# Input normalisation stage: clamp shared between VectorE and GpSimd, with the square root and row tails re-ordered around the next batch

A Trainium2 kernel in raw Bass, reviewed for correctness before it was run.

## The reference

~~~python
import numpy as np
import jax
import jax.numpy as jnp
def _softmax(x, axis=-1):
    return jax.nn.softmax(x, axis=axis)
def _gelu(x):
    return jax.nn.gelu(x, approximate=True)
def _silu(x):
    return jax.nn.silu(x)
def _sigmoid(x):
    return jax.nn.sigmoid(x)
def _layernorm(x, axis=-1, eps=1e-05):
    m = jnp.mean(x, axis=axis, keepdims=True)
    v = jnp.var(x, axis=axis, keepdims=True)
    return (x - m) / jnp.sqrt(v + eps)
def _scatter_add(tgt, idx, src, axis=0):
    return tgt.at[idx].add(src)
def _segment_sum(src, seg, n):
    return jax.ops.segment_sum(src, seg, n)
kernel_name = 'mk_prb_d1_jaxref_r4_3f738c'
def setup_inputs(seed: int=0):
    np.random.seed(seed)
    _w = jnp.asarray
    def _L0_attn_setup():
        import jax, jax.numpy as jnp
        import numpy as np
        HIDDEN = 1024
        N_HEADS = 32
        N_KV_HEADS = 8
        HEAD_DIM = HIDDEN // N_HEADS
        N_REP = N_HEADS // N_KV_HEADS
        KV_DIM = N_KV_HEADS * HEAD_DIM
        def _kaiming_uniform(key, out_f, in_f):
            bound = 1.0 / np.sqrt(in_f)
            return jax.random.uniform(key, (out_f, in_f), jnp.float32, -bound, bound)
        def bitnet_linear(x, weight, scale_param):
            s = jnp.maximum(jnp.mean(jnp.abs(weight), axis=1), 1e-08)
            binary_w = jnp.sign(weight / s[:, None])
            y = jnp.einsum('bsi,oi->bso', x, binary_w)
            y = y * (s * scale_param)[None, None, :]
            return jnp.nan_to_num(y, nan=0.0, posinf=1000000.0, neginf=-1000000.0)
        key = jax.random.key(seed)
        ks = jax.random.split(key, 5)
        return {'hidden_states': jax.random.normal(ks[0], (1, 512, HIDDEN), jnp.float32), 'q_weight': _kaiming_uniform(ks[1], HIDDEN, HIDDEN), 'q_scale': jnp.ones((HIDDEN,), jnp.float32), 'k_weight': _kaiming_uniform(ks[2], KV_DIM, HIDDEN), 'k_scale': jnp.ones((KV_DIM,), jnp.float32), 'v_weight': _kaiming_uniform(ks[3], KV_DIM, HIDDEN), 'v_scale': jnp.ones((KV_DIM,), jnp.float32), 'o_weight': _kaiming_uniform(ks[4], HIDDEN, HIDDEN), 'o_scale': jnp.ones((HIDDEN,), jnp.float32)}
    _L0_attn_in = _L0_attn_setup()
    def _L0_ffn_setup():
        import jax, jax.numpy as jnp
        import numpy as np
        GROUP_SIZE = 128
        def dequantize(imatrix, scales, zeros, group_size, out_dtype):
            rs = jnp.repeat(scales, group_size, axis=0)
            rz = jnp.repeat(zeros, group_size, axis=0)
            return ((imatrix.astype(rs.dtype) - rz.astype(rs.dtype)) * rs).astype(out_dtype)
        key = jax.random.key(seed)
        ks = jax.random.split(key, 10)
        H, I, G = (1024, 3584, GROUP_SIZE)
        B, S = (4, 512)
        x = jax.random.normal(ks[0], (B, S, H), dtype=jnp.float32)
        gate_w = jax.random.randint(ks[1], (H, I), 0, 16, dtype=jnp.int32)
        gate_z = jax.random.randint(ks[2], (H // G, I), 0, 16, dtype=jnp.int32)
        gate_s = jax.random.uniform(ks[3], (H // G, I), dtype=jnp.float32) * 0.01
        up_w = jax.random.randint(ks[4], (H, I), 0, 16, dtype=jnp.int32)
        up_z = jax.random.randint(ks[5], (H // G, I), 0, 16, dtype=jnp.int32)
        up_s = jax.random.uniform(ks[6], (H // G, I), dtype=jnp.float32) * 0.01
        down_w = jax.random.randint(ks[7], (I, H), 0, 16, dtype=jnp.int32)
        down_z = jax.random.randint(ks[8], (I // G, H), 0, 16, dtype=jnp.int32)
        down_s = jax.random.uniform(ks[9], (I // G, H), dtype=jnp.float32) * 0.01
        return {'x': x, 'gate_w': gate_w, 'gate_z': gate_z, 'gate_s': gate_s, 'up_w': up_w, 'up_z': up_z, 'up_s': up_s, 'down_w': down_w, 'down_z': down_z, 'down_s': down_s}
    _L0_ffn_in = _L0_ffn_setup()
    _d = {'L0_attn_hidden_states': _L0_attn_in['hidden_states'], 'L0_attn_q_weight': _L0_attn_in['q_weight'], 'L0_attn_q_scale': _L0_attn_in['q_scale'], 'L0_attn_k_weight': _L0_attn_in['k_weight'], 'L0_attn_k_scale': _L0_attn_in['k_scale'], 'L0_attn_v_weight': _L0_attn_in['v_weight'], 'L0_attn_v_scale': _L0_attn_in['v_scale'], 'L0_attn_o_weight': _L0_attn_in['o_weight'], 'L0_attn_o_scale': _L0_attn_in['o_scale'], 'L0_ffn_gate_w': _L0_ffn_in['gate_w'], 'L0_ffn_gate_z': _L0_ffn_in['gate_z'], 'L0_ffn_gate_s': _L0_ffn_in['gate_s'], 'L0_ffn_up_w': _L0_ffn_in['up_w'], 'L0_ffn_up_z': _L0_ffn_in['up_z'], 'L0_ffn_up_s': _L0_ffn_in['up_s'], 'L0_ffn_down_w': _L0_ffn_in['down_w'], 'L0_ffn_down_z': _L0_ffn_in['down_z'], 'L0_ffn_down_s': _L0_ffn_in['down_s']}
    _x0 = _d['L0_attn_hidden_states']
    _d['L0_attn_hidden_states'] = jax.random.normal(jax.random.fold_in(jax.random.key(seed), 1), (2, 1024, 1024), dtype=_x0.dtype)
    del _x0
    return _d
def reference(L0_attn_hidden_states, L0_attn_q_weight, L0_attn_q_scale, L0_attn_k_weight, L0_attn_k_scale, L0_attn_v_weight, L0_attn_v_scale, L0_attn_o_weight, L0_attn_o_scale, L0_ffn_gate_w, L0_ffn_gate_z, L0_ffn_gate_s, L0_ffn_up_w, L0_ffn_up_z, L0_ffn_up_s, L0_ffn_down_w, L0_ffn_down_z, L0_ffn_down_s):
    def _L0_attn_ref(hidden_states, q_weight, q_scale, k_weight, k_scale, v_weight, v_scale, o_weight, o_scale):
        import jax, jax.numpy as jnp
        import numpy as np
        HIDDEN = 1024
        N_HEADS = 32
        N_KV_HEADS = 8
        HEAD_DIM = HIDDEN // N_HEADS
        N_REP = N_HEADS // N_KV_HEADS
        KV_DIM = N_KV_HEADS * HEAD_DIM
        def _kaiming_uniform(key, out_f, in_f):
            bound = 1.0 / np.sqrt(in_f)
            return jax.random.uniform(key, (out_f, in_f), jnp.float32, -bound, bound)
        def bitnet_linear(x, weight, scale_param):
            s = jnp.maximum(jnp.mean(jnp.abs(weight), axis=1), 1e-08)
            binary_w = jnp.sign(weight / s[:, None])
            y = jnp.einsum('bsi,oi->bso', x, binary_w)
            y = y * (s * scale_param)[None, None, :]
            return jnp.nan_to_num(y, nan=0.0, posinf=1000000.0, neginf=-1000000.0)
        b, s, _ = hidden_states.shape
        q = bitnet_linear(hidden_states, q_weight, q_scale)
        k = bitnet_linear(hidden_states, k_weight, k_scale)
        v = bitnet_linear(hidden_states, v_weight, v_scale)
        q = q.reshape(b, s, N_HEADS, HEAD_DIM).transpose(0, 2, 1, 3)
        k = k.reshape(b, s, N_KV_HEADS, HEAD_DIM).transpose(0, 2, 1, 3)
        v = v.reshape(b, s, N_KV_HEADS, HEAD_DIM).transpose(0, 2, 1, 3)
        k = jnp.repeat(k, N_REP, axis=1)
        v = jnp.repeat(v, N_REP, axis=1)
        scores = jnp.einsum('bhqd,bhkd->bhqk', q, k) / np.sqrt(HEAD_DIM)
        attn = jax.nn.softmax(scores, axis=-1)
        out = jnp.einsum('bhqk,bhkd->bhqd', attn, v)
        out = out.transpose(0, 2, 1, 3).reshape(b, s, HIDDEN)
        return bitnet_linear(out, o_weight, o_scale)
    def _L0_ffn_ref(x, gate_w, gate_z, gate_s, up_w, up_z, up_s, down_w, down_z, down_s):
        import jax, jax.numpy as jnp
        import numpy as np
        GROUP_SIZE = 128
        def dequantize(imatrix, scales, zeros, group_size, out_dtype):
            rs = jnp.repeat(scales, group_size, axis=0)
            rz = jnp.repeat(zeros, group_size, axis=0)
            return ((imatrix.astype(rs.dtype) - rz.astype(rs.dtype)) * rs).astype(out_dtype)
        dt = x.dtype
        gate_proj = dequantize(gate_w, gate_s, gate_z, GROUP_SIZE, dt)
        up_proj = dequantize(up_w, up_s, up_z, GROUP_SIZE, dt)
        down_proj = dequantize(down_w, down_s, down_z, GROUP_SIZE, dt)
        gate = jax.nn.silu(jnp.dot(x, gate_proj))
        up = jnp.dot(x, up_proj)
        return jnp.dot(gate * up, down_proj)
    x = L0_attn_hidden_states
    xn = _layernorm(x, axis=-1)
    x = x + _L0_attn_ref(xn, L0_attn_q_weight, L0_attn_q_scale, L0_attn_k_weight, L0_attn_k_scale, L0_attn_v_weight, L0_attn_v_scale, L0_attn_o_weight, L0_attn_o_scale) + _L0_ffn_ref(xn, L0_ffn_gate_w, L0_ffn_gate_z, L0_ffn_gate_s, L0_ffn_up_w, L0_ffn_up_z, L0_ffn_up_s, L0_ffn_down_w, L0_ffn_down_z, L0_ffn_down_s)
    return x
_drawn_inputs = setup_inputs
def setup_inputs(seed=0):
    import zlib
    import numpy as np
    out = dict(_drawn_inputs(seed))
    spreads = {'L0_attn_q_scale': (1.0, 0.6),
     'L0_attn_k_scale': (1.0, 0.6),
     'L0_attn_v_scale': (1.0, 0.6),
     'L0_attn_o_scale': (1.0, 0.6)}
    factors = {'L0_attn_q_weight': 8.0,
     'L0_attn_k_weight': 8.0,
     'L0_attn_v_weight': 8.0,
     'L0_attn_o_weight': 8.0}
    for name, (base, spread) in spreads.items():
        noise = np.random.default_rng([zlib.crc32(name.encode()), seed]).standard_normal(out[name].shape)
        drawn = base * np.exp(spread * noise) if base else spread * noise
        out[name] = jnp.asarray(drawn.astype(out[name].dtype))
    for name, factor in factors.items():
        out[name] = (out[name] * factor).astype(out[name].dtype)
    return out
~~~

## The kernel before

This version passed the check below.

Parts that the change does not touch are left out, as marked.

~~~python
import concourse.bass as bass
from concourse import mybir
from contextlib import ExitStack
P = 128
T, H = 2048, 1024
S = 1024
KT = H // P
I = 3584
IT = I // P
PAIRS = IT // 2
D = 32
FQ, FK = 8, 2
NC = T // 512
NX = T // P
EPS = 1e-5
FMAX = 3.4028234663852886e38
XS = 256.0
QB = 4096.0
MU = 16384.0
HEADS_BODY, STEPS_BODY = 16, 128
LEAD_S = 20
RMAX = bass.bass_isa.ReduceOp.max
# ... lines 23 to 34 left out
def layer_kernel(nc, x, wq, sq, wk, sk, wv, sv, wo, so, gw, gz, gs, uw, uz, us, dw, dz, ds, out, zscr, wscr):
    f32, f16, i32 = mybir.dt.float32, mybir.dt.float16, mybir.dt.int32
    ALU = mybir.AluOpType
    ACT = mybir.ActivationFunctionType
    AX = mybir.AxisListType.X
    add, sub, mult, amin, amax, iseq = ALU.add, ALU.subtract, ALU.mult, ALU.min, ALU.max, ALU.is_equal
    ctx = ExitStack()
    with ctx:
        def sb(name, shape, dt=f32):
            return ctx.enter_context(nc.sbuf_tensor(name, shape, dt))
        def sem(name):
            return ctx.enter_context(nc.semaphore(name))
# ... lines 47 to 49 left out
        def view(zone, kb, words, dt=f32):
            v = zone[:, kb * 256:kb * 256 + words]
            return v if dt == f32 else v.bitcast(dt)
        xs = view(zone_a, 0, 16384).rearrange("p (n c) -> p n c", n=NX)
        znat = view(zone_b, 12, 3072, i32)[0:IT, :]
        zf16 = view(zone_b, 24, 1536, f16)[0:IT, :]
        bn = view(zone_b, 30, NX * 12).rearrange("p (n c) -> p n c", n=NX)
        wT = view(zone_b, 32, 6144, f16).rearrange("p (k c) -> p k c", k=KT)
        hst = view(zone_b, 56, 1024, f16).rearrange("p (n c) -> p n c", n=2)
# ... lines 59 to 89 left out
        hT = [view(zone_b, 48, 2048, f16).rearrange("p (c h n) -> p c h n", c=NC, h=2),
              view(zone_a, 32 + 24, 2048, f16).rearrange("p (c h n) -> p c h n", c=NC, h=2)]
        wf = view(zone_b, 56, 3072, f16).rearrange("p (u m c) -> p u m c", u=2, m=3)
        xin = view(zone_a, 32, 4096).rearrange("p (n c) -> p n c", n=4)
        fo = view(zone_a, 48, 4096).rearrange("p (n c) -> p n c", n=4)
        id32 = sb("id32", [P, P])
        id16 = sb("id16", [P, P], f16)
        zone_c = sb("zone_c", [P, 750])
        zst = zone_c[:, 0:512].bitcast(f16).rearrange("p (n c) -> p n c", n=2)
        mrow = zone_c[:, 512:640].bitcast(f16).rearrange("p (n c) -> p n c", n=2)
        tab = zone_c[:, 0:IT * 17].rearrange("p (t c) -> p t c", t=IT)
        dtab = zone_c[:, IT * 17:IT * 25].rearrange("p (t c) -> p t c", t=IT)
        sm = sb("sm", [P, 274])
        def cols(a, n):
            return sm[:, a:a + n]
        ssum, spar, cc = cols(0, 20), cols(20, 20), cols(40, 20)
        mv = cols(60, 32).rearrange("p (n c) -> p n c", n=NX)
        ve, sd_, rs, t4 = cols(92, 4), cols(96, 4), cols(100, 4), cols(104, 4)
        fl, mark = cols(108, NX), cols(124, NX)
        cm, cmr, fac, gam = cols(140, 3), cols(143, 3), cols(146, 3), cols(149, 1)
        mxs = cols(150, 32).rearrange("p (n h c) -> p n h c", n=2, h=2)
        mhl = cols(182, 8).bitcast(f16)
        pmx, pmx2, pmr = (cols(190 + 28 * j, 28) for j in range(3))
        pmr2 = cols(60, 28)
        scl = zone_c[:, 700:734].rearrange("p (u c) -> p u c", u=2)
        dscl = zone_c[:, 734:750].rearrange("p (u c) -> p u c", u=2)
        ps = ctx.enter_context(nc.psum_tensor("ps", [P, 8, 512], f32))
        def bank16(b):
            return ps[:, b, :].bitcast(f16)
        names = """x_in0 x_in1 x_in2 x_in3 w_in0 w_in1 par_in snat_in znat_in z_out ident sgn_done abs_done wT_pe wT_out
            stat_ok std_ok norm_ok xc_ok h_ok l_ok xh_pe xl_pe xh_out xl_out snat_pe z_ok pmx_ok pmr_ok
            cm_ok cmr_ok fac_ok chain
            qkv_pe y_ok r_ok h2_ok lq_ok vr_ok v_pe v_out
            q_in0 q_in1 q_in2 q_in3 m_in0 m_in1 m_in2 m_in3 k_in0 k_in1 v_in0 v_in1 const_ok
            s_pe max_ok mhl_ok m_pe mrow_ok st_pe exp_ok pv_pe ev_ok rc_ok mu_ok oh_ok ol_ok ost_out0 ost_out1
            piece_in sub_ok wz_out0 wz_out1 wgu_in0 wgu_in1 wd_in evb_ok
            wo_in0 wo_in1 wosgn_ok woabs_ok woT_pe woT_out co_ok o_pe yo_ok ro_ok acc_ok
            even_pe odd_pe act_ok pool_ok dve_ok sil_ok hp_ok hh_ok hl_ok scl0_in scl1_in dscl_in
            t_pe f_ok xr_in0 xr_in1 xr_in2 xr_in3 out_ok0 out_ok1 out_ok2 out_ok3""".split()
        s = {n: sem(n) for n in names}
        WSRC = [(wq, i * P) for i in range(FQ)] + [(wk, i * P) for i in range(FK)] + [(wv, i * P) for i in range(FK)]
        NW = len(WSRC)
        QKV = [10, 11] + list(range(10))
        GATE_UP = [(u, m, gp) for u in range(2) for m in range(2) for gp in range(4)]
        ROUNDS = [("gu",) + t for t in GATE_UP[:8]] + [("dn", ot, 0, 0) for ot in range(FQ)] \
            + [("gu",) + t for t in GATE_UP[8:]]
        def rounds(down, gateup):
            return [(r, t) for r, t in enumerate(ROUNDS) if (t[0] == "gu" and gateup) or (t[0] == "dn" and down)]
        def first_of(t):
            return t[0] == "gu" and t[3] == 0
        def by_vector(t, c):
            return not first_of(t) and c == 3 and t[:3] != ("gu", 0, 1)
        def chunks(down, gateup):
            out, n, a, b, g = [], 0, 0, 0, 0
            bank = {0: ("a", -3), 1: ("a", -2), 2: ("a", -1), 3: ("b", -1)}
            slots = {0: ("g", -6), 1: ("g", -5), 2: ("g", -4), 3: ("n", -13),
                     4: ("g", -3), 5: ("g", -2), 6: ("g", -1), 7: ("g", -19)}
            if gateup and not down:
                bank = {c: ("a", c - 4) for c in range(NC)}
                slots = {}
            for r, t in rounds(down, gateup):
                for c in range(NC):
                    kind, slot = "b" if by_vector(t, c) else "a", 4 * (r % 2) + c
                    pool = kind == "a" and not first_of(t)
                    out.append(dict(r=r, t=t, c=c, n=n, a=a, b=b, g=g, kind=kind, pool=pool, bank=bank[c],
                                    slot=slot, freed=slots.get(slot)))
                    bank[c] = (kind, a if kind == "a" else b)
                    if kind == "a":
                        slots[slot] = ("g", g) if pool else ("n", n)
                    n, a, b, g = n + 1, a + (kind == "a"), b + (kind == "b"), g + pool
            return out, (n, a, b, g)
        BODY = {"first": chunks(False, True), "full": chunks(True, True), "last": chunks(True, False)}
        def counts_before(k):
            return tuple(f + (k - 1) * g for f, g in zip(BODY["first"][1], BODY["full"][1]))
        ZERO = (0, 0, 0, 0)
        H_FULL = (((0, 1, 2, 3), (1, 3, 4, 5), (2, 4, 5, 6), (4, 5, 6, 7)),
                  ((8, 9, 10, 11), (10, 12, 14, 16), (16, 17, 18, 19), (17, 19, 20, 20)))
        H_STEPS = {"first": {(1, c, j): 16 + c + j for c in range(NC) for j in range(4)},
                   "full": {(w, c, j): H_FULL[w][j][c] for w in range(2) for j in range(4) for c in range(NC)},
                   "last": {}}
        def h_steps(kind, ch, mine):
            if ch["c"] != 1:
                return []
            return sorted((j, w, c) for (w, c, j), r in H_STEPS[kind].items() if r == ch["r"] and j in mine)
        def wait_products(eng, w, m, c, n0, g0):
            if by_vector(("gu", 1 - w, m, 1), c):
                eng.wait_ge(s["dve_ok"], n0 + (-16, 0, 16, 32)[2 * w + m] + 4)
            else:
                eng.wait_ge(s["pool_ok"], g0 + (-9, 0, 9, 21)[2 * w + m])
        def target(t, c, w=1):
# ... lines 180 to 192 left out
        def _(sp):
            w_sem = [s["w_in0"], s["w_in1"]]
            def load_x(bt):
                for i in range(4 * bt, 4 * bt + 4):
                    b, r0 = i // 8, (i % 8) * P
                    sp.dma_start(xs[:, i, :], x[b, r0:r0 + P, :]).then_inc(s[f"x_in{bt}"], 16)
            def load_w(k):
                if k >= 2:
# ... lines 201 to 220 left out
            for k in range(9, NW):
                load_w(k)
            sp.wait_ge(s["z_ok"], 1)
            sp.dma_start(zscr.rearrange("t m c -> t (m c)"), zf16).then_inc(s["z_out"], 16)
            def load_q(hd, g, buf):
# ... lines 226 to 247 left out
            def load_piece(t, p):
                t, m, j = t + p // 6, p % 6 // 2, p % 2
                if m < 2:
                    src = (gw, uw)[m].rearrange("(g p) i -> p g i", p=P)[:, 4 * j:4 * j + 4, bass.ts(t, P)]
                    dst = wst.rearrange("p (g c) -> p g c", g=4)
                else:
                    src, dst = dw[bass.ts(t, P), j * 512:(j + 1) * 512], wst
                sp.dma_start(dst, src).then_inc(s["piece_in"], 16)
# ... lines 256 to 274 left out
            def sp_attention(it, first, last):
                for e in range(STEPS_BODY):
                    n, k, gi = e // 8, e % 8, e // 32
                    if e % 3 == 0 and e // 3 < 42:
                        next_piece(it, e // 3, last)
                    if e % 32 == 2 and not (last and gi == 3):
                        sp.wait_ge(s["pv_pe"], 128 * it + 32 * gi + 2)
                        ng = gi + 1
                        sp.nop(nofuse=True)
                        load_kv(ng % 4, it + ng // 4, 4 * it + ng, ng % 2)
                    if k == 6 and (n + 2 < 16 or not last):
                        sp.wait_ge(s["mrow_ok"], 16 * it + n + 3)
                        load_m((n + 2) % 4, n % 2)
                    if k == 7 and (n + 4 < 16 or not last):
                        sp.wait_ge(s["st_pe"], 128 * it + 8 * n + 8)
                        nx = n + 4
                        sp.nop(nofuse=True)
                        load_q(nx, (4 * it + nx // 4), nx % 4)
                    if e % 32 == 31 and not (first and gi == 0):
                        store_output(it, gi - 1)
                if last:
# ... lines 296 to 341 left out
            for j in range(2):
                sp.wait_ge(s[f"wz_out{j}"], 16 * 84 + 16)
            load_gate_up(0, 0)
            scales(0, 0)
            sp_ffn(0, 0, True, False)
            with sp.Fori(1, PAIRS - 1) as k:
                sp_ffn(k, counts_before(k)[0], False, False)
            sp_ffn(PAIRS - 1, counts_before(PAIRS - 1)[0], False, True)
            sp.wait_ge(s["dve_ok"], counts_before(PAIRS)[0] - 32 + 4)
            sp.dma_start(dscl[:, :, :], dtab[:, IT - 2:IT, :]).then_inc(s["dscl_in"], 16)
            def rows_out(j):
                sp.wait_ge(s["f_ok"], j + 1)
                sp.dma_start(out[j // 8, (j % 8) * P:(j % 8) * P + P, :], fo[:, j % 4, :]).then_inc(s[f"out_ok{j % 4}"], 16)
            sp.wait_ge(s["hl_ok"], 8 * PAIRS)
            for i in range(NX):
                if i >= 4:
                    rows_out(i - 4)
                sp.dma_start(xin[:, i % 4, :], x[i // 8, (i % 8) * P:(i % 8) * P + P, :]).then_inc(s[f"xr_in{i % 4}"], 16)
            for j in range(NX - 4, NX):
                rows_out(j)
            for j in range(4):
                sp.wait_ge(s[f"out_ok{j}"], 16 * NX // 4)
        @block.gpsimd
        def _(pool):
            nc.gpsimd.memset(id32[:], 0.0).then_inc(s["ident"], 1)
            nc.gpsimd.memset(id16[:], 0.0).then_inc(s["ident"], 1)
            pool.wait_ge(s["ident"], 2)
            for m in (id32, id16):
                nc.gpsimd.affine_select(out=m[:], in_=m[:], compare_op=ALU.not_equal, fill=1.0, base=0,
                                        pattern=[[-1, P]], channel_multiplier=1).then_inc(s["ident"], 1)
            for i in range(NX):
                pool.wait_ge(s["norm_ok"], i + 1)
                nc.gpsimd.tensor_scalar(xs[:, i, :], xs[:, i, :], 64.0, -64.0, amin, amax).then_inc(s["xc_ok"], 1)
            pool.wait_ge(s["cm_ok"], 1)
            nc.gpsimd.partition_all_reduce(cmr, cm, P, RMAX).then_inc(s["cmr_ok"], 1)
            pool.wait_ge(s["qkv_pe"], 12 * NC)
            pool.wait_ge(s["lq_ok"], 10 * NC + 1)
            nc.gpsimd.memset(kst[96:98, :, :], MU).then_inc(s["const_ok"], 1)
            pool.wait_ge(s["const_ok"], 1)
            nc.gpsimd.memset(vst[:, :, :, 32:64], 1.0).then_inc(s["const_ok"], 1)
            def divide(it, gi):
                pool.wait_ge(s["rc_ok"], 64 * it + 16 * gi + 16)
                nc.gpsimd.tensor_tensor(num[:, gi % 2, :], num[:, gi % 2, :], den[:, gi % 2, :], mult
                                        ).then_inc(s["mu_ok"], 1)
            def tail_of(it, gi):
                pool.wait_ge(s["oh_ok"], 4 * it + gi + 1)
                nc.gpsimd.tensor_tensor(ost[:, gi % 2, 1, :], num[:, gi % 2, :], ost[:, gi % 2, 0, :], sub
                                        ).then_inc(s["ol_ok"], 1)
            with pool.Fori(0, 4) as it:
                for gi in range(4):
                    divide(it, gi)
                    tail_of(it, gi)
            pool.wait_ge(s["pmx_ok"], 1)
            nc.gpsimd.partition_all_reduce(pmr, pmx, P, RMAX).then_inc(s["pmr_ok"], 1)
            pool.wait_ge(s["pmx_ok"], 2)
            nc.gpsimd.partition_all_reduce(pmr2, pmx2, P, RMAX).then_inc(s["pmr_ok"], 1)
            def pool_ffn(kind, before):
                n0, _, _, g0 = before
                for q in BODY[kind][0]:
                    if q["pool"]:
                        if not (kind == "first" and q["g"] < 3):
                            pool.wait_ge(s["pool_ok"], g0 + q["g"] - 2)
                        pool.wait_ge(s["dve_ok"], n0 + q["n"] + 5)
                        to = target(q["t"], q["c"])
                        nc.gpsimd.tensor_tensor(to, to, tmp[:, q["slot"], :], add).then_inc(s["pool_ok"], 1)
            pool_ffn("first", ZERO)
            with pool.Fori(1, PAIRS) as k:
                pool_ffn("full", counts_before(k))
            pool_ffn("last", counts_before(PAIRS))
        @block.scalar
        def _(act):
            A = nc.scalar.activation
            w_sem = [s["w_in0"], s["w_in1"]]
            def evac_x(i):
                act.wait_ge(s["xh_pe"], i + 1)
                A(xT[:, 0, :, i * P:(i + 1) * P], bank16(2 + 2 * (i % 2)).rearrange("p (k c) -> p k c", k=KT),
                  ACT.Copy).then_inc(s["xh_out"], 1)
                act.wait_ge(s["xl_pe"], i + 1)
                A(xT[:, 1, :, i * P:(i + 1) * P], bank16(3 + 2 * (i % 2)).rearrange("p (k c) -> p k c", k=KT),
                  ACT.Copy).then_inc(s["xl_out"], 1)
            def signs(bt):
                for k in range(3 * bt, 3 * bt + 3):
                    act.wait_ge(w_sem[k % 2], 16 * (k // 2 + 1))
                    if k >= 1:
                        act.wait_ge(s["wT_pe"], k)
                    A(wsg, wraw[:, k % 2, :], ACT.Sign).then_inc(s["sgn_done"], 1)
            signs(0)
            for bt in range(4):
                act.wait_ge(s["stat_ok"], bt + 1)
                A(sd_, ve, ACT.Sqrt).then_inc(s["std_ok"], 1)
                if bt + 1 < 4:
                    signs(bt + 1)
                for i in range(4 * bt, 4 * bt + 4):
                    act.wait_ge(s["xc_ok"], i + 1)
                    if i >= 2:
                        act.wait_ge(s["xh_pe"], i - 1)
                        act.wait_ge(s["l_ok"], i - 1)
                    A(hst[:, i % 2, :], xs[:, i, :], ACT.Copy, scale=fl[:, i:i + 1]).then_inc(s["h_ok"], 1)
                    if i > 4 * bt:
                        evac_x(i - 1)
                evac_x(4 * bt + 3)
            act.sem_inc(s["y_ok"], 6)
            act.wait_ge(s["fac_ok"], 1)
            act.wait_ge(s["z_out"], 16)
            def act_qkv(b2, s2):
                c = 2 * b2 + s2
                for p in range(12):
                    f = QKV[p]
                    act.wait_ge(s["qkv_pe"], 12 * c + p + 1)
                    act.wait_ge(s["r_ok"], 12 * c + p + 1)
                    A(y2[:, p % 2, :], ps[:, p % 6, :], ACT.Copy, scale=cc[:, f:f + 1]).then_inc(s["y_ok"], 1)
                    if p >= 3:
                        head(c, b2, s2, p - 1)
                head(c, b2, s2, 11)
            def head(c, b2, s2, p):
                f = QKV[p]
                act.wait_ge(s["r_ok"], 12 * c + p + 3)
                src, k = (r2[:, p % 2, :], 0 if f < 8 else 1)
                if f < 8:
                    dst = qz[:, bass.ds(b2 * 8 + f, 1), 0, s2 * 512:(s2 + 1) * 512].rearrange("p a c -> p (a c)")
                else:
                    dst = kz[:, bass.ds(b2 * 2 + (f - 8), 1), 0, s2 * 512:(s2 + 1) * 512].rearrange("p a c -> p (a c)")
                act.nop(nofuse=True)
                A(dst, src, ACT.Copy, scale=fac[:, k:k + 1]).then_inc(s["h2_ok"], 1)
# ... lines 466 to 479 left out
            def evacuate(it, n, j):
                half, gi = j // 2, n // 4
                rows = slice(32 * (n % 4), 32 * (n % 4) + 32)
                if j == 0:
                    act.wait_ge(s["pv_pe"], 128 * it + 8 * n + 10)
                    if n % 4 == 0:
                        act.wait_ge(s[f"ost_out{gi % 2}"], 32 * it + 16 * (gi // 2) + 16)
                dst = (den if j % 2 else num)[rows, gi % 2, half * 512:(half + 1) * 512]
                r0 = 64 * half + 32 * (j % 2)
                A(dst, ps[r0:r0 + 32, 6 + n % 2, :], ACT.Copy).then_inc(s["ev_ok"], 1)
# ... lines 490 to 492 left out
            def act_attention(it, first, last):
                for e in range(STEPS_BODY):
                    n, k = e // 8, e % 8
                    if e + 2 < STEPS_BODY or not last:
                        exp_step(128 * it, e + 2)
                    if k < 4 and not (first and n == 0):
                        evacuate(it, n - 1, k)
                    if e % 32 == 30 and not (first and e < 32):
                        head_of(it, e // 32 - 1)
                if last:
# ... lines 503 to 528 left out
            def act_ffn(kind, k, before):
                n0, a0, _, g0 = before
                seen = -1
                for ch in BODY[kind][0]:
                    r, c = ch["r"], ch["c"]
                    if r != seen and r in (0, 8, 16):
                        wait_scales(act, r, k)
                    seen = r
                    if ch["kind"] == "a":
                        act.wait_ge(s["even_pe"], n0 + ch["n"] + 1)
                        if ch["freed"]:
                            who, place = ch["freed"]
                            if who == "g":
                                act.wait_ge(s["pool_ok"], g0 + place + 1)
                            else:
                                act.wait_ge(s["dve_ok"], n0 + place + 5)
                        A(tmp[:, ch["slot"], :], ps[:, c, :], ACT.Copy, scale=scale_col(ch["t"], 0)
# ... lines 546 to 548 left out
            def act_h(w, step, k, c, n0, g0):
                u = 1 - w
                g = gu[:, u, 0, c * 512:(c + 1) * 512]
                if step == 0:
                    wait_products(act, w, 0, c, n0, g0)
                    A(g, g, ACT.Silu).then_inc(s["sil_ok"], 1)
                else:
                    act.wait_ge(s["hp_ok"], 8 * k - 4 + 4 * w + c + 1)
                    A(hT[u][:, c, 0, :], g, ACT.Copy).then_inc(s["hh_ok"], 1)
# ... lines 558 to 566 left out
        def _(dve):
            V = nc.vector
# ... lines 569 to 572 left out
            def weights(bt):
                for k in range(3 * bt, 3 * bt + 3):
# ... lines 575 to 578 left out
                    V.tensor_copy(wT[:, :, k * P:(k + 1) * P],
                                  bank16(k % 2).rearrange("p (k c) -> p k c", k=KT)).then_inc(s["wT_out"], 1)
            def statistics(bt):
                dve.wait_ge(s[f"x_in{bt}"], 64)
                for i in range(4 * bt, 4 * bt + 4):
                    ch.inc(V.bn_stats(bn[:, i, 0:6], xs[:, i, 0:512]))
                    ch.inc(V.bn_stats(bn[:, i, 6:12], xs[:, i, 512:1024]))
                settle()
                for i in range(4 * bt, 4 * bt + 4):
                    ch.inc(V.bn_aggr(mv[:, i, :], bn[:, i, :]))
                settle()
                b4 = slice(4 * bt, 4 * bt + 4)
                V.tensor_scalar(ve, mv[:, b4, 1], EPS, None, add).then_inc(s["stat_ok"], 1)
                ch.inc(V.tensor_scalar(fl[:, b4], mv[:, b4, 1], 0.0, 0.0, mult, iseq))
                ch.inc(V.tensor_scalar(mark[:, b4], mv[:, b4, 0], 0.0, None, mult))
                settle()
                ch.inc(V.tensor_scalar(fl[:, b4], fl[:, b4], XS, None, mult))
            def normalise(bt):
                dve.wait_ge(s["std_ok"], bt + 1)
                if bt > 0:
                    dve.wait_ge(s["norm_ok"], 4 * bt)
                ch.inc(V.reciprocal(rs, sd_))
                settle()
                ch.inc(V.tensor_tensor(t4, rs, rs, mult))
                settle()
                ch.inc(V.tensor_tensor(t4, t4, ve, mult))
                settle()
                ch.inc(V.tensor_scalar(t4, t4, -0.5, 1.5, mult, add))
                settle()
                ch.inc(V.tensor_tensor(rs, rs, t4, mult))
                settle()
                for i in range(4 * bt, 4 * bt + 4):
                    V.tensor_scalar(xs[:, i, :], xs[:, i, :], mv[:, i, 0:1], rs[:, i % 4:i % 4 + 1], sub, mult
                                    ).then_inc(s["norm_ok"], 1)
            def row_tails(bt):
                for i in range(4 * bt, 4 * bt + 4):
                    dve.wait_ge(s["h_ok"], i + 1)
                    if i >= 2:
                        dve.wait_ge(s["xl_pe"], i - 1)
                    V.scalar_tensor_tensor(lst[:, i % 2, :], xs[:, i, :], fl[:, i:i + 1], hst[:, i % 2, :],
                                           mult, sub).then_inc(s["l_ok"], 1)
            weights(0)
            for bt in range(4):
                statistics(bt)
                if bt > 0:
                    row_tails(bt - 1)
                normalise(bt)
                if bt + 1 < 4:
                    weights(bt + 1)
            row_tails(3)
            dve.wait_ge(s["znat_in"], 48)
            V.tensor_copy(zf16, znat).then_inc(s["z_ok"], 1)
            dve.wait_ge(s["par_in"], 64)
            dve.wait_ge(s["abs_done"], NW)
            def channel_scales(a, b):
                ch.inc(V.tensor_scalar(cc[:, a:b], ssum[:, a:b], 1.0 / H, 1e-8, mult, amax))
                settle()
                ch.inc(V.tensor_tensor(cc[:, a:b], cc[:, a:b], spar[:, a:b], mult))
                settle()
                ch.inc(V.tensor_scalar(cc[:, a:b], cc[:, a:b], FMAX, -FMAX, amin, amax))
                settle()
            channel_scales(0, 12)
            ch.inc(V.tensor_scalar(cc[:, 0:12], cc[:, 0:12], 1.0 / XS, None, mult))
            settle()
            for j, (a, b) in enumerate(((0, 8), (8, 10), (10, 12))):
                ins = V.tensor_reduce(cm[:, j:j + 1], cc[:, a:b], AX, amax, apply_absolute_value=True)
                if j < 2:
                    ch.inc(ins)
                else:
                    ins.then_inc(s["cm_ok"], 1)
            dve.wait_ge(s["cmr_ok"], 1)
            ch.inc(V.tensor_scalar(cmr, cmr, 1e-30, None, amax))
            settle()
            ch.inc(V.reciprocal(fac, cmr))
            ch.inc(V.tensor_tensor(gam, cmr[:, 0:1], cmr[:, 1:2], mult))
            settle()
            ch.inc(V.tensor_scalar(gam, gam, (256.0 * 1024.0 / QB) ** 2 / float(D) ** 0.5, None, mult))
            V.tensor_scalar(fac, fac, QB / (256.0 * 1024.0), None, mult).then_inc(s["fac_ok"], 1)
            def guard(y, r, f):
                ch.inc(V.tensor_scalar(r, y, 1e6, -1e6, amin, amax))
                ch.inc(V.tensor_scalar(f, y, 0.0, 0.0, mult, iseq))
                settle()
# ... lines 661 to 665 left out
            def dve_qkv(b2, s2):
                c = 2 * b2 + s2
                for p in range(12):
                    dve.wait_ge(s["y_ok"], 12 * c + p + 7)
                    dve.wait_ge(s["r_ok"], 12 * c + p + 2)
                    if p >= 2:
                        dve.wait_ge(s["lq_ok"], 10 * c + max(p - 3, 0) + 1)
                    dst = rv2[:, p, :] if p < 2 else r2[:, p % 2, :]
                    guard(y2[:, p % 2, :], dst, fin).then_inc(s["r_ok"], 1)
                    if p < 2:
# ... lines 676 to 687 left out
            def tail(c, b2, s2, p):
                f = QKV[p]
                dve.wait_ge(s["h2_ok"], 10 * c + p - 1)
                k = 0 if f < 8 else 1
                z, f0 = (qz, b2 * 8 + f) if f < 8 else (kz, b2 * 2 + (f - 8))
                hd = z[:, bass.ds(f0, 1), 0, s2 * 512:(s2 + 1) * 512].rearrange("p a c -> p (a c)")
                to = z[:, bass.ds(f0, 1), 1, s2 * 512:(s2 + 1) * 512].rearrange("p a c -> p (a c)")
                V.scalar_tensor_tensor(to, r2[:, p % 2, :], fac[:, k:k + 1], hd, mult, sub).then_inc(s["lq_ok"], 1)
            with dve.Fori(0, 2) as b2:
                ch.enter(ch0, b2, 48)
# ... lines 698 to 701 left out
            def row_max(i0, i, par, qt):
                for h2 in range(2):
                    dve.wait_ge(s["s_pe"], 2 * (i0 + i) + h2 + 1)
                    V.tensor_reduce(mxs[:, par, h2, qt:qt + 1], ps[:, h2, :], AX, amax).then_inc(s["max_ok"], 1)
            def split_max(i0, i, par):
                dve.wait_ge(s["max_ok"], 2 * (i0 + i) + 4)
                ch.inc(V.tensor_tensor(mxs[:, par, 0, :], mxs[:, par, 0, :], mxs[:, par, 1, :], amax))
                settle()
                ch.inc(V.tensor_scalar(mhl[:, 0:8], mxs[:, par, 0, :], -1.0 / MU, None, mult))
                settle()
                V.scalar_tensor_tensor(mhl[:, 8:16], mxs[:, par, 0, :], -1.0 / MU, mhl[:, 0:8], mult, sub
                                       ).then_inc(s["mhl_ok"], 1)
            def copy_rows(count, par, bank):
# ... lines 715 to 725 left out
            def dequantise(it, p):
                dve.wait_ge(s["piece_in"], 32 * (42 * it + p + 1))
                V.tensor_tensor(zst[:, p % 2, :], wst, zst[:, p % 2, :], sub).then_inc(s["sub_ok"], 1)
            def invert(it, gi, i):
                if i == 0:
# ... lines 731 to 733 left out
            def dve_attention(it, first, last):
                left = []
                for e in range(STEPS_BODY):
                    n, k = e // 8, e % 8
                    hd, qt = (n + 2, 4 + k) if k < 4 else (n + 3, k - 4)
                    if not (last and hd > 15):
                        row_max(128 * it, LEAD_S + e, hd % 2, qt)
                        if k == 3:
                            split_max(128 * it, LEAD_S + e, hd % 2)
                    if k == 5 and not (last and n + 2 > 15):
                        copy_rows(16 * it + n + 3, n % 2, 6 + (n + 1) % 2)
                    if e % 32 == 4 and not (first and e < 32):
                        left = [(e // 32 - 1, i) for i in range(16)]
                    if e % 3 == 0 and e // 3 < 42:
                        dequantise(it, e // 3)
                    elif left:
# ... lines 750 to 754 left out
            CHA = 32
# ... lines 756 to 775 left out
            V.tensor_scalar(cc[:, 12:20], cc[:, 12:20], fac[:, 2:3], None, mult).then_inc(s["co_ok"], 1)
            dve.wait_ge(s["snat_pe"], 1)
            for j in range(2):
                dve.wait_ge(s[f"wz_out{j}"], 16 * 84 + 16)
# ... lines 780 to 785 left out
            settle()
            V.tensor_reduce(pmx, tab[:, :, 0:KT], AX, amax, apply_absolute_value=True).then_inc(s["pmx_ok"], 1)
            V.tensor_reduce(pmx2, tab[:, :, KT:2 * KT], AX, amax, apply_absolute_value=True).then_inc(s["pmx_ok"], 1)
            dve.wait_ge(s["pmr_ok"], 2)
            ch.inc(V.tensor_tensor(pmr, pmr, pmr2, mult))
            settle()
            ch.inc(V.tensor_scalar(pmr, pmr, XS * XS, 1e-30, mult, amax))
            settle()
            ch.inc(V.reciprocal(pmx, pmr))
# ... lines 795 to 819 left out
            def dve_ffn(kind, k, before):
                n0, a0, b0, g0 = before
                seen, every = -1, BODY[kind][0]
                for i, q in enumerate(every):
                    r, c, t = q["r"], q["c"], q["t"]
                    if r != seen and r in (0, 8, 16):
                        wait_scales(dve, r, k)
                    seen = r
                    if c == 0:
                        for own in every[i:i + NC]:
                            if own["kind"] == "b":
# ... lines 831 to 833 left out
                                V.scalar_tensor_tensor(to, ps[:, own["c"], :], scale_col(t, 0), to, mult, add
                                                       ).then_inc(s["evb_ok"], 1)
                    w = 2 if q["kind"] == every[i + 1 - c % 2]["kind"] == "a" and every[i - c % 2]["kind"] == "a" else 1
                    if w == 2 and c % 2:
                        continue
                    rest = to = target(t, c, w)
                    if q["kind"] == "b":
                        dve.wait_ge(s["evb_ok"], b0 + q["b"] + 1)
                    else:
                        rest = tmp[:, q["slot"]:q["slot"] + w, :].rearrange("p a c -> p (a c)")
                        dve.wait_ge(s["act_ok"], a0 + q["a"] + w + 4)
                        if q["pool"]:
                            to = rest
                    dve.wait_ge(s["odd_pe"], n0 + q["n"] + w)
                    V.scalar_tensor_tensor(to, ps[:, 4 + c:4 + c + w, :].rearrange("p a c -> p (a c)"), scale_col(t, 1),
                                           rest, mult, add).then_inc(s["dve_ok"], w)
                    for j, w, hc in h_steps(kind, every[i + 1 - c % 2], (1, 3)) if c < 2 else ():
                        dve_h(w, j, k, hc, n0, g0)
            def dve_h(w, step, k, c, n0, g0):
# ... lines 853 to 855 left out
                if step == 1:
                    wait_products(dve, w, 1, c, n0, g0)
                    dve.wait_ge(s["sil_ok"], n)
                    V.scalar_tensor_tensor(g, g, scl[:, u, 16:17], up, mult, mult).then_inc(s["hp_ok"], 1)
                else:
                    dve.wait_ge(s["hh_ok"], n)
                    V.tensor_tensor(hT[u][:, c, 1, :], g, hT[u][:, c, 0, :], sub).then_inc(s["hl_ok"], 1)
            dve_ffn("first", 0, ZERO)
            with dve.Fori(1, PAIRS) as k:
# ... lines 865 to 880 left out
        def _(pe):
            MM = nc.tensor.matmul
            TR = nc.tensor.transpose
# ... lines 884 to 906 left out
            pe.wait_ge(s["wT_out"], NW)
            pe.wait_ge(s["xh_out"], NX)
            pe.wait_ge(s["xl_out"], NX)
            def pe_qkv(c):
                for p in range(12):
# ... lines 912 to 957 left out
            def pe_attention(it, last_body):
                for e in range(STEPS_BODY):
# ... lines 960 to 962 left out
                    if k == 0:
                        pe.wait_ge(s["ev_ok"], 64 * it + 4 * n + 4)
                        pe.wait_ge(s["mrow_ok"], 16 * it + n + 2 if not (last_body and n == 15) else 64)
                    pe.wait_ge(s["exp_ok"], 128 * it + e + 3)
                    for a in range(2):
# ... lines 968 to 995 left out
            for o in range(FQ):
                last = TR(ps[:, 7, o * IT:(o + 1) * IT], snat_d[:, o * P:(o + 1) * P], id32[0:IT, 0:IT])
            last.then_inc(s["snat_pe"], 1)
            for i in range(FQ):
                pe.wait_ge(s["wosgn_ok"], i + 1)
# ... lines 1001 to 1021 left out
            def pe_ffn(kind, k, before):
                n0, a0, b0, _ = before
                every = BODY[kind][0]
                for i in range(0, len(every), NC):
# ... lines 1026 to 1033 left out
                    for odd in range(2):
                        for c in range(NC):
# ... lines 1036 to 1045 left out
                            for part in range(2):
# ... lines 1047 to 1053 left out
                                last = MM(ps[:, 4 * odd + c, :], lhsT, rhs, start=(part == 0), stop=(part == 1))
                            last.then_inc(s["odd_pe" if odd else "even_pe"], 1)
            pe.wait_ge(s["yo_ok"], 2 + 32)
            pe_ffn("first", 0, ZERO)
# ... lines 1058 to 1069 left out
_INS = ['L0_attn_hidden_states', 'L0_attn_q_weight', 'L0_attn_q_scale', 'L0_attn_k_weight', 'L0_attn_k_scale',
# ... lines 1071 to 1073 left out
def kernel(**inputs):
# ... lines 1075 to 1080 left out
    for name in _INS:
        a = _np.ascontiguousarray(inputs[name])
        arrays[f"in_{name}_dram"] = a
        args.append(nc.dram_tensor(f"in_{name}_dram", a.shape, _mybir.dt.from_np(a.dtype), kind="ExternalInput").ap())
    args.append(nc.dram_tensor("out_0_dram", (2, 1024, 1024), _mybir.dt.float32, kind="ExternalOutput").ap())
    args.append(nc.dram_tensor("zero_points", (28, 3, 1024), _mybir.dt.float16, kind="Internal").ap())
    args.append(nc.dram_tensor("dequantised", (28, 3, 128, 1024), _mybir.dt.float16, kind="Internal").ap())
# ... lines 1088 to 1091 left out
~~~

## The change

The stage that normalises x and splits it into fp16 head and tail is re-pipelined. Tiles 2 and 3 of each batch of four are normalised first and clamped on GpSimd (`xp_ok`), while VectorE clamps tiles 0 and 1 itself (`xc_ok`). ScalarE takes the next batch's square root half-way through the current batch. VectorE then normalises the next batch between the two halves of the current batch's row tails, so ScalarE finds the next tiles ready.

~~~diff
--- before.py
+++ after.py
@@ -116,9 +116,9 @@
         ps = ctx.enter_context(nc.psum_tensor("ps", [P, 8, 512], f32))
         def bank16(b):
             return ps[:, b, :].bitcast(f16)
         names = """x_in0 x_in1 x_in2 x_in3 w_in0 w_in1 par_in snat_in znat_in z_out ident sgn_done abs_done wT_pe wT_out
-            stat_ok std_ok norm_ok xc_ok h_ok l_ok xh_pe xl_pe xh_out xl_out snat_pe z_ok pmx_ok pmr_ok
+            stat_ok std_ok norm_ok xc_ok xp_ok h_ok l_ok xh_pe xl_pe xh_out xl_out snat_pe z_ok pmx_ok pmr_ok
             cm_ok cmr_ok fac_ok chain
             qkv_pe y_ok r_ok h2_ok lq_ok vr_ok v_pe v_out
             q_in0 q_in1 q_in2 q_in3 m_in0 m_in1 m_in2 m_in3 k_in0 k_in1 v_in0 v_in1 const_ok
             s_pe max_ok mhl_ok m_pe mrow_ok st_pe exp_ok pv_pe ev_ok rc_ok mu_ok oh_ok ol_ok ost_out0 ost_out1
@@ -368,11 +368,13 @@
             pool.wait_ge(s["ident"], 2)
             for m in (id32, id16):
                 nc.gpsimd.affine_select(out=m[:], in_=m[:], compare_op=ALU.not_equal, fill=1.0, base=0,
                                         pattern=[[-1, P]], channel_multiplier=1).then_inc(s["ident"], 1)
-            for i in range(NX):
-                pool.wait_ge(s["norm_ok"], i + 1)
-                nc.gpsimd.tensor_scalar(xs[:, i, :], xs[:, i, :], 64.0, -64.0, amin, amax).then_inc(s["xc_ok"], 1)
+            for bt in range(4):
+                for j in range(2):
+                    i = 4 * bt + 2 + j
+                    pool.wait_ge(s["norm_ok"], 4 * bt + j + 1)
+                    nc.gpsimd.tensor_scalar(xs[:, i, :], xs[:, i, :], 64.0, -64.0, amin, amax).then_inc(s["xp_ok"], 1)
             pool.wait_ge(s["cm_ok"], 1)
             nc.gpsimd.partition_all_reduce(cmr, cm, P, RMAX).then_inc(s["cmr_ok"], 1)
             pool.wait_ge(s["qkv_pe"], 12 * NC)
             pool.wait_ge(s["lq_ok"], 10 * NC + 1)
@@ -424,16 +426,20 @@
                     act.wait_ge(w_sem[k % 2], 16 * (k // 2 + 1))
                     if k >= 1:
                         act.wait_ge(s["wT_pe"], k)
                     A(wsg, wraw[:, k % 2, :], ACT.Sign).then_inc(s["sgn_done"], 1)
-            signs(0)
-            for bt in range(4):
+            def deviation(bt):
                 act.wait_ge(s["stat_ok"], bt + 1)
                 A(sd_, ve, ACT.Sqrt).then_inc(s["std_ok"], 1)
+            signs(0)
+            deviation(0)
+            for bt in range(4):
                 if bt + 1 < 4:
                     signs(bt + 1)
                 for i in range(4 * bt, 4 * bt + 4):
-                    act.wait_ge(s["xc_ok"], i + 1)
+                    if i % 4 == 2 and bt + 1 < 4:
+                        deviation(bt + 1)
+                    act.wait_ge(s["xc_ok" if i % 4 < 2 else "xp_ok"], 2 * bt + i % 2 + 1)
                     if i >= 2:
                         act.wait_ge(s["xh_pe"], i - 1)
                         act.wait_ge(s["l_ok"], i - 1)
                     A(hst[:, i % 2, :], xs[:, i, :], ACT.Copy, scale=fl[:, i:i + 1]).then_inc(s["h_ok"], 1)
@@ -606,27 +612,34 @@
                 ch.inc(V.tensor_scalar(t4, t4, -0.5, 1.5, mult, add))
                 settle()
                 ch.inc(V.tensor_tensor(rs, rs, t4, mult))
                 settle()
-                for i in range(4 * bt, 4 * bt + 4):
-                    V.tensor_scalar(xs[:, i, :], xs[:, i, :], mv[:, i, 0:1], rs[:, i % 4:i % 4 + 1], sub, mult
+                for j in (2, 3, 0, 1):
+                    i = 4 * bt + j
+                    V.tensor_scalar(xs[:, i, :], xs[:, i, :], mv[:, i, 0:1], rs[:, j:j + 1], sub, mult
                                     ).then_inc(s["norm_ok"], 1)
-            def row_tails(bt):
-                for i in range(4 * bt, 4 * bt + 4):
+                for j in range(2):
+                    i = 4 * bt + j
+                    dve.wait_ge(s["norm_ok"], 4 * bt + j + 3)
+                    V.tensor_scalar(xs[:, i, :], xs[:, i, :], 64.0, -64.0, amin, amax).then_inc(s["xc_ok"], 1)
+            def row_tails(tiles):
+                for i in tiles:
                     dve.wait_ge(s["h_ok"], i + 1)
                     if i >= 2:
                         dve.wait_ge(s["xl_pe"], i - 1)
                     V.scalar_tensor_tensor(lst[:, i % 2, :], xs[:, i, :], fl[:, i:i + 1], hst[:, i % 2, :],
                                            mult, sub).then_inc(s["l_ok"], 1)
             weights(0)
+            statistics(0)
+            normalise(0)
             for bt in range(4):
-                statistics(bt)
-                if bt > 0:
-                    row_tails(bt - 1)
-                normalise(bt)
                 if bt + 1 < 4:
                     weights(bt + 1)
-            row_tails(3)
+                    statistics(bt + 1)
+                row_tails(range(4 * bt, 4 * bt + 2))
+                if bt + 1 < 4:
+                    normalise(bt + 1)
+                row_tails(range(4 * bt + 2, 4 * bt + 4))
             dve.wait_ge(s["znat_in"], 48)
             V.tensor_copy(zf16, znat).then_inc(s["z_ok"], 1)
             dve.wait_ge(s["par_in"], 64)
             dve.wait_ge(s["abs_done"], NW)
~~~

## The check

The check is the build for the chip, then a run in the instruction-level simulator with its race detector on. The run must end, and the outputs must be finite and agree with the reference within bounds. The ways it can end:

A. it passes
B. a data race: two accesses to the same memory (SBUF, PSUM or DRAM) that nothing orders, a PSUM bank conflict among them
C. a semaphore race: a wait that different increments can meet, or an increment or clear that is not ordered with a wait and can change what the wait sees
D. deadlock or hang: instructions wait on each other for ever, whether the build finds the cycle, the simulator stops, or the run times out
E. NaN or inf turns up in an output or on the way
F. wrong values: finite, but they differ from the reference by more than the check allows
G. a read of memory that was never written or still holds another tile's data, or an access out of bounds
H. the build refuses the kernel: no space, an operand or instruction that the hardware rules do not allow, or a check of the builder such as low-precision accumulation
I. the chip stops the program with an error

## The review, before the run

The risks are the renumbered semaphores, a new cycle between VectorE, ScalarE and TensorE, and the small buffers `ve`, `sd_`, `rs` shared by all batches.

**Counts.** `for j in (2, 3, 0, 1)` leaves `norm_ok` at 4bt+1 after tile 2, 4bt+2 after tile 3, 4bt+3 after tile 0 and 4bt+4 after tile 1.
- GpSimd waits `4 * bt + j + 1` for tile 4bt+2+j, which matches.
- VectorE waits `4 * bt + j + 3` for tile 4bt+j, which matches, so its in-place clamp follows its own write.
- ScalarE waits `2 * bt + i % 2 + 1` on `xc_ok` or `xp_ok`. Each counts two per batch, ending at 8. Tile 14 needs `xp_ok` 7 and tile 15 needs 8.
- Each semaphore is raised by one engine, in order.

**Small buffers.**
- `ve`: `statistics(bt+1)` rewrites it after `normalise(bt)`. That call waited `std_ok`, so ScalarE's read is over, and it settled the `t4 * ve` product.
- `sd_`: `deviation(bt+1)` waits `stat_ok` bt+2, raised after `normalise(bt)` settled its `reciprocal(rs, sd_)`.
- `rs`: `normalise(bt+1)` waits `norm_ok` 4(bt+1), so the four readers are done.
- `fl`: the last scaling in `statistics` is not settled at once. The row tails that follow read the earlier batch's columns, and the first `settle()` in `normalise` covers it before any `norm_ok`, `xc_ok` or `xp_ok` lets ScalarE read it.
- The chain counts do not move: the new clamps raise `xc_ok`, not `chain`.

**xs, hst, lst.** Row tails wait `h_ok` i+1, which follows ScalarE's wait on either clamp, so a GpSimd clamp is ordered before VectorE's read. `hst` reuse keeps `xh_pe` and `l_ok` at i-1, and `lst` reuse keeps `xl_pe` i-1. Later users of `zone_a` stay behind `evac_x(15)`, which needs `xl_pe` 16 and so `l_ok` 16.

**Cycle hunt.** VectorE now runs W0 S0 N0, W1 S1 R(0,1) N1 R(2,3), W2 S2 R(4,5) N2 R(6,7), and so on. ScalarE runs signs0 D0, signs1 x0 x1 evac0 D1 x2 evac1 x3 evac2 evac3, signs2.
- evac0 needs `xl_pe` 1, hence `l_ok` 1, from R(0,1), which precedes N1.
- D1 needs `stat_ok` 2 from S1, which also precedes R(0,1). N1 needs D1, which waits on nothing from N1.
- R(2) needs `h_ok` 3 from x2, which follows D1 and needs only `xp_ok` 1, `xh_pe` 1 and `l_ok` 1.
- evac1 needs `l_ok` 2, already given. evac2 and evac3 need `l_ok` 3 and 4 from R(2,3), which follows N1.
- signs2 comes after evac3. W2 comes after R(2,3), so the two meet on TensorE after its batch 0, as before.
- x4 needs `xc_ok` 3 from N1 and `l_ok` 3.
- At the end, N3 runs inside bt=2, D3 sits before x10, and batch 3 has no further square root.

TensorE's order is not shown. The old version ran weights(bt+1) and statistics(bt+1) before the row tails of bt, and those dependencies stay. The new order only moves the last two tails behind a normalise that does not depend on them. SP's loads feed weights and statistics in the same sequence.

**Other.** PSUM banks and their waits are unchanged. The semaphore list grows from 110 to 111, under the 256 on the core, of which some are reserved. All 16 tiles are clamped exactly once, with the same limits on fp32, so the numerics do not move. The VectorE clamp is an ordinary SBUF `tensor_scalar`.

**Least trust.** An omitted line could still wait for `xc_ok` at 16, which would now stop at 8 and hang. Every visible `xc_ok` wait was converted, and the natural consumers downstream use `xh_out`, `xl_out` and `l_ok`. The omitted TensorE interleaving comes next.

A 93%, B 2%, C 1%, D 2%, E 0.3%, F 0.8%, G 0.3%, H 0.4%, I 0.2%.
Forecast: A.

## The result

The version passed the check.

## Which parts matter

Each of these was run through the same check:

- the change without its part at lines 372 to 374 (from `for i in range(NX):`) of the kernel before: failed with a data race ("RaceCondition: Single-core race (core 0) / READ(zone_a) without proper synchronization with prior op WRITE(zone_a) which is DVE instruction #30, but this READ is only synchronized with DVE instructions through #28. / Prior Instruction I-6586 : DVE TensorScalarPtr out=[dt.float32@zone_a_set:[[16384, 128], [1, 1024]]] in=[dt.float32@zone_a_set:[[16384, 128], [1, 1024]], dt.float32@sm_set+60:[[274, 128], [1, 1]], dt.float32@sm_set+100:[[274, 128], [1, 1]]] op0=AluOpType.subtract reverse0=False op1=AluOpType.mult reverse1=False apply_transpose=False is_tenso")
- the change without its part at lines 435 to 435 (from `act.wait_ge(s["xc_ok"], i + 1)`) of the kernel before: deadlocked ("DeadlockException: Deadlock detected! / simulate(): machine quiescent with 14 timeline(s) still parked — deadlock: /   core 0 I-12463: parked on SemWait { wait: SyncWait { sync_type: semaphore, id: 120, ant_name: Some("h_ok"), wait_mode: sem_ge_imm, wait_value: Some(3), wait_reg: None }, receive_overhead_ns: 12 }")

## Why

The pass and two runs with a part left out decide the main points. The rest is read from the printed lines.

**Write order against `norm_ok`.** `for j in (2, 3, 0, 1)` raises `norm_ok` to 4bt+1 for tile 2 of the batch, 4bt+2 for tile 3, 4bt+3 for tile 0 and 4bt+4 for tile 1. GpSimd now takes `i = 4 * bt + 2 + j` behind `pool.wait_ge(s["norm_ok"], 4 * bt + j + 1)`, so it waits for exactly the write of the tile it clamps.

With the old GpSimd loop kept, the wait for `norm_ok` 1 admits tile 0, but that count comes from tile 2's write. The run reported a race whose prior write has inputs at `sm_set+60` and `sm_set+100`. `mv` starts at column 60 with two columns per tile, and `rs` starts at 100, so this is tile 0 of batch 0. The read was ordered through #28 and the write was #30. Two instructions apart fits the order 2, 3, 0. The printed message does not name the reader's engine; the kept GpSimd loop fits.

**Two clamp semaphores.** VectorE alone raises `xc_ok`, for tiles 0 and 1 of a batch. GpSimd alone raises `xp_ok`, for tiles 2 and 3. Each rises by two per batch, and ScalarE waits `2 * bt + i % 2 + 1` on the right one. A clamped tile then reaches VectorE's row tail through `h_ok`.

**The square root inside the batch.** With the part at line 435 put back, both the new wait and the call `deviation(bt + 1)` are gone.
- ScalarE copies tiles 0 and 1 on `xc_ok` 1 and 2, then stops before tile 2 at `xc_ok` 3.
- VectorE's third `xc_ok` raise is inside `normalise(1)`. That call begins with `dve.wait_ge(s["std_ok"], bt + 1)`, a wait for 2, and only `deviation(1)` would raise it.
- `h_ok` therefore stays at 2, and the report shows a waiter for 3. VectorE's own wait for `h_ok` 3 comes after `normalise(1)`, which it cannot finish, so that waiter probably stands in omitted lines.

This run does not separate the two halves of the part. With only the wait put back and the call kept, the counts let ScalarE reach tile 4 and stop at `xc_ok` 5. Tiles 2 and 3 would also lose their ordering against GpSimd's clamp. That variant was not run.

**Where the call stands.** `deviation(bt + 1)` comes before tile 2's copy, ahead of `evac_x(4 * bt + 2)`. Placed after that evacuation, ScalarE would wait for `xl_pe` 3, which by the visible code should need `l_ok` 3. VectorE raises `l_ok` 3 in the second half of the row tails, after `normalise(1)`, which waits for that same square root. Not run, and the TensorE lines are omitted.

**VectorE's own clamp.** It reads what VectorE wrote in place two VectorE instructions earlier. `dve.wait_ge(s["norm_ok"], 4 * bt + j + 3)` orders the pair. The Trainium skill's VectorE page says the drain does not make a read after a write on the same engine safe. The stale reads it measured were between consecutive instructions, and it lists a semaphore or one intervening VectorE instruction as removing them. Dropping this wait was not run.

**Shared small buffers.** `ve` is rewritten by `statistics(bt + 1)` only after `normalise(bt)` has waited for `std_ok` and settled its reads. `sd_` is rewritten behind `stat_ok`, which VectorE raises after its `reciprocal(rs, sd_)` has settled. The unchanged `dve.wait_ge(s["norm_ok"], 4 * bt)` keeps the next `reciprocal` off `rs` until all four readers are done.

**Not settled.** No run isolates the split row tails, the order of `normalise`, or any gain in time.

## On a chip

The pass does not show whether sharing the clamp saves time on a chip. The Trainium skill's SBUF page says a VectorE `tensor_scalar` in a 2-port mode and a GpSimd instruction lock each other out of a shared port pair, and the code now runs clamps on both engines. Nothing shown was run on a chip.

## The review in hindsight

The forecast of A was right. Two steps decided it.

The first was the list of `norm_ok` values after each write in the order 2, 3, 0, 1, set against every wait. The run that kept the old GpSimd loop raced on tile 0, which is the mismatch those counts exclude in the new code.

The second was the cycle hunt, which wrote out the orders of VectorE and ScalarE through the first batch, "signs1 x0 x1 evac0 D1 x2 evac1 x3 evac2 evac3" against "W1 S1 R(0,1) N1 R(2,3)". It checked that D1 needs S1 and nothing from N1, and that evac2 and evac3 are the first to need row tails behind N1. The run without the part at line 435, which holds D1 and the new wait, deadlocked with `h_ok` short of 3.

The review named an omitted `xc_ok` wait as the least trusted place and gave D 2%. The pass shows that no such wait hung. The recount of 110 semaphores growing to 111 agrees with the printed list. No real flaw shows.

## What to carry to other kernels

When the order in which a loop writes its tiles changes, write down the semaphore's value after each write and compare it with the tile every waiter then touches; a count that is reached does not say which tile is ready. When work counted by one semaphore is split between two engines, recompute every wait for the new totals, because an old wait can ask for a count that comes too late or never. When a step moves across a loop body, write out the full order of every engine involved and check that each wait's raiser stands ahead of anything that depends on that wait.
